# Two gated cross-attention layers with routed experts and LoRA feed-forward

A Trainium2 kernel in raw Bass, and a series of changes to it. Each change is traced through the code, then its result is given.

The kernel keeps 4096 rows resident in `x_res` as eight chunks of four 128-row tiles and runs two attention layers, a routed expert stage with low-rank up and down tables, and a LoRA feed-forward. Each attention layer is a software pipeline over steps j in which every engine handles a different chunk per stage. TensorE does the transposes and matmuls into eight PSUM banks, ScalarE and VectorE evacuate the banks and do the normalisation and softmax work, GpSimd computes the reciprocal square roots and prepares tables, and the sync queue issues the DMAs. The step buffers are rings carved out of a few large SBUF regions, and bank 0 serves both the context transposes and the `mln_s` transposes. All ordering between engines comes from hand-written semaphore increments and `wait_ge` calls.

## The inputs

The reference program's inputs, by name, type and shape:

~~~text
x: float32 [64, 64, 128]
ctx_1024: float32 [64, 64, 128]
g_xattn: float32 [2]
g_ffn: float32 [2]
L0_xattn_Wq: float32 [128, 128]
L0_xattn_bq: float32 [128]
L0_xattn_Wk: float32 [128, 128]
L0_xattn_bk: float32 [128]
L0_xattn_Wv: float32 [128, 128]
L0_xattn_bv: float32 [128]
L0_xattn_Wff: float32 [128, 128]
L0_xattn_bff: float32 [128]
L0_ffn_W_up: float32 [64, 1024]
L0_ffn_A_up: float32 [64, 64, 32]
L0_ffn_B_up: float32 [64, 64, 32]
L0_ffn_scale_up: float32 [1]
L0_ffn_bias_up: float32 [4096]
L0_ffn_W_down: float32 [64, 4096]
L0_ffn_A_down: float32 [64, 32, 64]
L0_ffn_B_down: float32 [64, 32, 64]
L0_ffn_scale_down: float32 [1]
L0_ffn_bias_down: float32 [1024]
L1_xattn_Wq: float32 [128, 128]
L1_xattn_bq: float32 [128]
L1_xattn_Wk: float32 [128, 128]
L1_xattn_bk: float32 [128]
L1_xattn_Wv: float32 [128, 128]
L1_xattn_bv: float32 [128]
L1_ffn_Wg: float32 [4, 128]
L1_ffn_bg: float32 [4]
L1_ffn_Wi: float32 [512, 128]
L1_ffn_Wo: float32 [128, 512]
L1_ffn_A: float32 [4, 4, 128]
L1_ffn_B: float32 [4, 512, 4]
~~~

## The kernel

This version passes the check below. Parts that the changes do not touch are left out, as marked.

~~~python
from contextlib import ExitStack
import concourse.bass as bass
from concourse import mybir
F32 = mybir.dt.float32
BF16 = mybir.dt.bfloat16
U32 = mybir.dt.uint32
I32 = mybir.dt.int32
ALU = mybir.AluOpType
ACT = mybir.ActivationFunctionType
AX_X = mybir.AxisListType.X
ROWS, D = 4096, 128
TILES = ROWS // 128
CHUNK = 4
W = CHUNK * D
CHUNKS = TILES // CHUNK
EXPERTS = 64
EPS = 1e-5
NEWTON = 3
KEEP_UP, KEEP_UP2, KEEP_DOWN, KEEP_DOWN2 = 40, 16, 16, 16
SCALE = float(D) ** -0.5
HIDDEN, FC = 512, 4
LORA_E, LORA_R = 4, 4
LR = LORA_E * LORA_R
PROJ = LORA_E + LR
def spread(ap, axis, n):
    u = ap.unsqueeze(axis)
    shape = list(u.shape)
    shape[axis] = n
    return u.broadcast_to(shape)
def flamingo_kernel(nc, x_in, ctx_in, consts, gates, rows, cols, attn_w, w_up_router, w_down_router,
                    a_up, b_up, a_down, b_down, bias_up, bias_down, wi_t, wo_t, wg_a, lora_b, out):
    with ExitStack() as ctx:
        def sb(name, n, dt=F32, p=128):
            return ctx.enter_context(nc.sbuf_tensor(name, [p, n], dt))
        def sem(name):
            return ctx.enter_context(nc.semaphore(name))
        banks = ctx.enter_context(nc.psum_tensor("banks", [128, 8, 512], F32))
# ... lines 38 to 85 left out
        def step_buf(region, at, n, k):
            return region[:, at + (k % n) * W:at + (k % n) * W + W]
        def ctx_ring(L, k):
            return step_buf(region_h, 4096, 4, k) if L == 0 else step_buf(region_t, 2048, 4, k)
        A = region_a
# ... lines 91 to 131 left out
        H = region_h
# ... lines 133 to 195 left out
        dve_step, pool_step = sem("dve_step"), sem("pool_step")
        block = ctx.enter_context(nc.Block())
        def here(k):
            return 0 <= k < CHUNKS
        ATT_STEPS = [range(CHUNKS + 5), range(CHUNKS + 3)]
        FF_STEPS = range(CHUNKS + 3)
        UP_CASTS = {8: (0,), 9: (1,), 10: (2,), 11: (3, 4), 12: (5, 6, 7)}
        UP_RESTS = {9: (0,), 10: (1,), 12: (2, 3)}
        ATT1_EARLY = {3: 0, 6: 1}
        FF_EARLY = {8: 0, 9: 1}
        SPLIT = 8
        def split_cast(act, n, raw, hm, lo):
            tb, stage = ((0, 0), (1, 0), (0, 1), (0, 2), (1, 1), (1, 2), (0, 3), (1, 3))[n]
            src = raw[:, tb * 2048:(tb + 1) * 2048]
            if stage == 1:
                act.wait_ge(split_pool, tb + 1)
            if stage == 3:
                act.wait_ge(split_pool, tb + 3)
            dst, part = ((hm[tb], slice(0, 128)), (hm[tb], slice(64, 128)), (lo[tb], slice(0, 64)),
                         (lo[tb], slice(0, 64)))[stage]
            act.activation(dst[part, :], src[part, :], ACT.Copy).then_inc(split_act, 1)
        def split_rest(pool, n, raw, hm, lo):
            tb, part = n % 2, slice(0, 128) if n < 2 else slice(0, 64)
            src = raw[part, tb * 2048:(tb + 1) * 2048]
            pool.wait_ge(split_act, (1, 2, 4, 6)[n])
            pool.tensor_tensor(src, src, (hm if n < 2 else lo)[tb][part, :], ALU.subtract
                               ).then_inc(split_pool, 1)
        def x_blocks(t):
            return (x_bd(t).rearrange("p (n x g i) -> p n x g i", n=4, x=2, g=4),
                    xT[:, t * 128:(t + 1) * 128].rearrange("p (n i) -> p n i", n=4))
        def q_out(L, k, eng):
            S = att[L]
            eng.wait_ge(S["q_pe"], k + 1)
            if k >= 2:
                eng.wait_ge(S["s_pe"], k - 1)
            if L == 0:
                eng.tensor_scalar(qT_s(L, k), banks[:, 3, :], bq[L], None, ALU.add).then_inc(S["q"], 1)
            else:
                eng.activation(qT_s(L, k), banks[:, 3, :], ACT.Identity, bias=bq[L]).then_inc(S["q"], 1)
        def linker(eng, step_sem):
            count = [0]
            def link(ins):
                count[0] += 1
                ins.then_inc(step_sem, 1)
                eng.wait_ge(step_sem, count[0])
            return link
        @block.sync
        def _(sp):
# ... lines 244 to 248 left out
            sp.dma_start(w_att[:, :], attn_w).then_inc(weights_in, 16)
            sp.dma_start(gate[:, :], gates.broadcast_to([128, 6])).then_inc(small_in, 16)
            sp.dma_start(row_c[:, :], rows.broadcast_to([128, 260])).then_inc(small_in, 16)
            sp.dma_start(col_c[:, :], cols).then_inc(small_in, 16)
            for k in range(1, CHUNKS):
# ... lines 254 to 257 left out
                if k >= 4:
                    sp.wait_ge(att[0]["u_pe"], k - 3)
                sp.dma_start(ctx_ring(0, k).rearrange("p (t d) -> p t d", t=CHUNK),
                             ctx_in[k * CHUNK:(k + 1) * CHUNK].rearrange("t p d -> p t d")
# ... lines 262 to 267 left out
                if k == 3:
# ... lines 269 to 271 left out
                    sp.dma_start(bias_rows[:, :], bias_down).then_inc(router_in, 16)
            sp.wait_ge(g_pe, 32)
            for tb, table in enumerate((a_down, b_down)):
                for half in range(2):
                    sp.dma_start(raw_dn[64 * half:64 * half + 64, tb * 2048:tb * 2048 + 2048],
                                 table).then_inc(down_raw_in, 16)
            sp.wait_ge(s2_pe, TILES // 2)
            for half in range(2):
                sp.dma_start(wd_bd[64 * half:64 * half + 64, :].rearrange("p (j x e) -> p j x e", j=64, x=2)[:, :, half, :],
                             w_down_router).then_inc(wd_in, 16)
            sp.wait_ge(split_act, SPLIT + 6)
            for k in range(CHUNKS):
                if k >= 4:
                    sp.wait_ge(att[1]["u_pe"], k - 3)
                sp.dma_start(ctx_ring(1, k).rearrange("p (t d) -> p t d", t=CHUNK),
                             ctx_in[k * CHUNK:(k + 1) * CHUNK].rearrange("t p d -> p t d")
                             ).then_inc(ctx_in_sem[k % 4], 16)
                if k == 3:
                    sp.wait_ge(d1_pe, TILES)
                    sp.dma_start(wi_s, wi_t).then_inc(lora_in, 16)
                    sp.dma_start(wo_s, wo_t).then_inc(lora_in, 16)
                    sp.dma_start(wga_s, wg_a).then_inc(lora_in, 16)
                    for i in range(6):
                        sp.dma_start(lb_raw[i * LR:(i + 1) * LR, :], lora_b).then_inc(lora_in, 16)
            for k in range(CHUNKS):
                sp.wait_ge(ff["y"], k + 1)
                sp.dma_start(out[k * CHUNK:(k + 1) * CHUNK].rearrange("t p d -> p t d"),
                             x_res[:, k * W:(k + 1) * W].rearrange("p (t d) -> p t d", t=CHUNK)
                             ).then_inc(stored, 16)
            sp.wait_ge(stored, 16 * CHUNKS)
        @block.gpsimd
        def _(pool):
            link = linker(pool, pool_step)
            chains = [0]
            def rstd_chain(ks, home, done, used):
                n = CHUNK * len(ks)
                m = mv[:, 16 * (chains[0] % 2):16 * (chains[0] % 2) + 2 * n].rearrange("p (t c) -> p t c", c=2)
                var, half = newton[:, 0:n], newton[:, 2 * CHUNK:2 * CHUNK + n]
                y = rstd[:, home:home + n]
                chains[0] += 1
                pool.wait_ge(mv_ready, chains[0])
                if used:
                    pool.wait_ge(*used)
                link(pool.tensor_scalar(var, m[:, :, 1], EPS, None, ALU.add))
                link(pool.tensor_scalar(y.bitcast(I32), var.bitcast(I32), -0.5, float(0x5F3759DF),
                                        ALU.mult, ALU.add))
                for i in range(NEWTON):
                    link(pool.tensor_tensor(half, y, y, ALU.mult))
                    link(pool.tensor_tensor(half, half, var, ALU.mult))
                    link(pool.tensor_scalar(half, half, -0.5, 1.5, ALU.mult, ALU.add))
                    link(pool.tensor_tensor(y, half, y, ALU.mult))
                link(pool.tensor_tensor(half, m[:, :, 0], y, ALU.mult))
                link(pool.tensor_scalar(shift[:, home:home + n], half, -1.0, None, ALU.mult))
                pool.nop().then_inc(done, 1)
            def pair_chain(p, S, before):
                used = (S["ln"], 2 * p - 2) if p >= 2 else (before["ln"], 2 * p + 6) if before else None
                rstd_chain((2 * p, 2 * p + 1), 2 * CHUNK * (p % 2), S["stats"], used)
            def lora_factors(n):
                pick = lambda c: sel[:, c:c + 1].broadcast_to([96, HIDDEN])
                if n == 0:
                    pool.wait_ge(lora_in, 16 * 9)
                    link(pool.tensor_copy(lb_hi, lb_raw))
                elif n == 1:
                    link(pool.tensor_tensor(lb_raw, lb_raw, lb_hi, ALU.subtract))
                elif n == 2:
                    link(pool.tensor_copy(lb_mid, lb_raw))
                elif n == 3:
                    link(pool.tensor_tensor(lb_raw, lb_raw, lb_mid, ALU.subtract))
                    link(pool.tensor_tensor(lb_hi, lb_hi, pick(0), ALU.mult))
                elif n == 4:
                    link(pool.tensor_tensor(lb_mid, lb_mid, pick(1), ALU.mult))
                    link(pool.tensor_tensor(lb_part, lb_raw, pick(2), ALU.mult))
                elif n == 5:
                    link(pool.tensor_tensor(lb_part, lb_part, lb_mid, ALU.add))
                    pool.tensor_tensor(lb_part, lb_part, lb_hi, ALU.add).then_inc(ff["lb"], 1)
                    pool.wait_ge(ff["lb"], 1)
            def attention_step(L, j):
                S, before = att[L], att[0] if L else None
                if L == 0 and j == 0:
                    pair_chain(0, S, before)
                    pool.wait_ge(bias_ready, 2)
                if j % 2 == 0 and here(j + 2) and (L, j) != (1, 0):
                    pair_chain(j // 2 + 1, S, before)
                k = j
                if here(k):
                    pool.wait_ge(S["ln"], k + 1)
                    xk = x_res[:, k * W:(k + 1) * W].rearrange("p (t d) -> p t d", t=CHUNK)
                    pool.tensor_tensor(xk, xk, spread(bias_x[:, L * 128:(L + 1) * 128], 1, CHUNK),
                                       ALU.add).then_inc(S["xb"], 1)
                    pool.wait_ge(S["xb"], k + 1)
                k = j - 3
                if here(k) and L == 0:
                    rstd_chain((k,), CHUNK * (4 + k % 2), m_stats, (m_ln, k - 1) if k >= 2 else None)
                elif L == 1 and j in (6, 7):
                    pair_chain(j - 6, ff, att[1])
                if L == 1 and 3 <= j < 9:
                    lora_factors(j - 3)
                for n in UP_RESTS.get(j, ()) if L == 0 else ():
                    split_rest(pool, n, raw_up, up_hm, up_lo)
                    pool.wait_ge(split_pool, n + 1)
            for tb in range(2):
                link(pool.memset(up_lo[tb][64:128, :], 0.0))
            pool.memset(region_r[:, :], 0.0).then_inc(tables_up, 1)
            pool.wait_ge(tables_up, 1)
            for j in ATT_STEPS[0]:
                attention_step(0, j)
            pool.wait_ge(router_in, 16 * 4)
            link(pool.tensor_scalar(bias_rows[:, :], bias_rows[:, :], tgate[:, 2:3], None, ALU.mult))
            for k in range(CHUNKS):
                pool.wait_ge(m_ln, k + 1)
                xk = x_res[:, k * W:(k + 1) * W].rearrange("p (t d) -> p t d", t=CHUNK)
                pool.tensor_tensor(xk, xk, spread(bias_rows[:, :], 1, CHUNK), ALU.add).then_inc(down_bias, 1)
                pool.wait_ge(down_bias, k + 1)
            pool.wait_ge(m_xt, CHUNKS)
            wd_off = wd_bd.rearrange("p (k j x e) -> p k j x e", k=4, j=16, x=2)
            for t in range(TILES):
                if t == 2:
                    pool.wait_ge(g_pe, 32)
                    pool.memset(shared[:, :], 0.0).then_inc(tables_up, 1)
                    pool.wait_ge(tables_up, 2)
                if t >= 3:
                    pool.wait_ge(s1_pe, t - 2)
                dst, src = x_blocks(t)
                link(pool.tensor_copy(dst[96:128, :, 0, 3, :], src[64:96, :, :]))
                pool.tensor_copy(dst[96:128, :, 1, 3, :], src[96:128, :, :]).then_inc(xbd_pool, 1)
                pool.wait_ge(xbd_pool, t + 1)
                if 20 <= t < 28:
                    if t == 20:
                        pool.wait_ge(s2_pe, TILES // 2)
                    x = t % 2
                    pool.memset(wd_off[64 * x:64 * x + 64, (t - 20) // 2, :, 1 - x, :], 0.0).then_inc(wd_zero, 1)
                    pool.wait_ge(wd_zero, t - 19)
            for part in range(3):
                pool.wait_ge(xbd_ready if part == 0 else s2_pe, TILES)
                v = dn_part[part].rearrange("p (m x i) -> p m x i", m=64, x=2)
                link(pool.memset(v[0:64, :, 1, :], 0.0))
                pool.memset(v[64:128, :, 0, :], 0.0).then_inc(split_zero, 1)
                pool.wait_ge(split_zero, part + 1)
            pool.wait_ge(split_act, SPLIT + 6)
            pool.memset(region_t[:, 0:2048], 0.0).then_inc(split_zero, 1)
            def ff_step(j):
                k = j - 2
                if here(k):
                    for fc in range(FC):
                        part = slice(fc * W, (fc + 1) * W)
                        pool.wait_ge(ff["h2"], FC * k + fc + 1)
                        pool.wait_ge(ff["h1"], FC * k + fc + 1)
                        if k >= 2 and fc == 0:
                            pool.wait_ge(ff["o_pe"], k - 1)
                        pool.tensor_tensor(h_s(k)[:, part], h1_s[:, part], h2_s[:, part], ALU.add).then_inc(ff["h"], 1)
                if j % 2 == 0 and here(j + 4):
                    pair_chain(j // 2 + 2, ff, att[1])
            for t in range(TILES):
# ... lines 425 to 427 left out
                xt = x_res[:, t * 128:(t + 1) * 128]
                pool.tensor_tensor(xt, xt, y_r(t), ALU.add).then_inc(x2, 1)
                if t - 24 in ATT1_EARLY:
                    attention_step(1, ATT1_EARLY[t - 24])
# ... lines 432 to 439 left out
        def _(act):
            def copy(dst, src):
                return act.activation(dst, src, ACT.Copy)
            act.wait_ge(small_in, 48)
            act.activation(tgate[:, :], gate[:, 0:4], ACT.Tanh).then_inc(gates_ready, 1)
            def normalise(dst, k, pairs, stats_sem, done_sem):
                act.wait_ge(stats_sem, k // 2 + 1 if pairs else k + 1)
                for i in range(CHUNK):
                    j = CHUNK * (k % 4 if pairs else 4 + k % 2) + i
                    ins = act.activation(dst[:, i * D:(i + 1) * D], x_res[:, k * W + i * D:k * W + (i + 1) * D],
                                         ACT.Identity, bias=shift[:, j:j + 1], scale=rstd[:, j:j + 1])
                ins.then_inc(done_sem, 1)
            def attention_step(L, j):
                S = att[L]
                if j == 0:
                    if L == 1:
                        act.wait_ge(db_pe, 32)
                    normalise(ln_s(L, 0), 0, True, S["stats"], S["ln"])
                k = j - 3
                if here(k):
                    act.wait_ge(S["pt_pe"], k + 1)
                    if k >= 2:
                        act.wait_ge(S["u_pe"], k - 1)
                    copy(pT_s(L, k), banks[:, 5, :]).then_inc(S["pt"], 1)
                k = j
                if here(k):
                    act.wait_ge(S["ctxT_pe"], k + 1)
                    if k >= 2:
                        act.wait_ge(S["k_pe"], k - 1)
                    copy(ctxT_s(L, k), banks[:, 0, :]).then_inc(S["ctxT"], 1)
                k = j - 2
                if here(k):
                    act.wait_ge(S["sm"], k + 1)
                    if k >= 2:
                        act.wait_ge(S["pt_pe"], k - 1)
                        act.wait_ge(S["x"], k - 1)
                    for i in range(CHUNK):
                        j2 = (k % 2) * CHUNK + i
                        ins = act.activation(prob_s(L, k)[:, i * D:(i + 1) * D], sm_s(L, k)[:, i * D:(i + 1) * D],
                                             ACT.Exp, bias=negm[:, j2:j2 + 1], scale=SCALE,
                                             accum_out=rsum[:, j2:j2 + 1])
                    ins.then_inc(S["prob"], 1)
                k = j - 1
                if here(k):
                    act.wait_ge(S["k_pe"], k + 1)
                    if k >= 2:
                        act.wait_ge(S["s_pe"], k - 1)
                    act.activation(kT_s(L, k), banks[:, 2, :], ACT.Identity, bias=bk[L]).then_inc(S["k"], 1)
                    if L == 1:
                        q_out(L, k, act)
                k = j - 5
                if L == 0 and here(k):
                    act.wait_ge(m_lnT_pe, k + 1)
                    copy(lnT_all[:, k * W:(k + 1) * W], banks[:, 0, :]).then_inc(m_lnT, 1)
                k = j + 1
                if here(k):
                    if k >= 2:
                        act.wait_ge(S["lnT_pe"], k - 1)
                    normalise(ln_s(L, k), k, True, S["stats"], S["ln"])
                k = j - 4
                if L == 0 and here(k):
                    if k >= 2:
                        act.wait_ge(m_lnT_pe, k - 1)
                        act.wait_ge(m_xt, k - 1)
                    normalise(mln_s(k), k, False, m_stats, m_ln)
                for n in UP_CASTS.get(j, ()) if L == 0 else ():
                    if n == 0:
                        act.wait_ge(up_raw_in, 64)
                    split_cast(act, n, raw_up, up_hm, up_lo)
            for j in ATT_STEPS[0]:
                attention_step(0, j)
            act.wait_ge(ru["log_pe"], 3)
            copy(logT_up.rearrange("p (q t n) -> p t q n", q=4, n=4),
                 banks[0:64, 2, :].rearrange("p (t q n) -> p t q n", q=4, n=4)).then_inc(ru["log"], 1)
            act.wait_ge(ru["gap"], 1)
            act.activation(egap[:, :], gap[:, :], ACT.Exp).then_inc(ru["egap"], 1)
            act.wait_ge(ru["oh_pe"], 1)
            copy(oh_up_T[:, 0:512].rearrange("p (s P x) -> p s x P", s=2, x=2),
                 banks[:, 4, :].rearrange("p (s x P) -> p s x P", s=2, x=2)).then_inc(ru["ohT_a"], 1)
            def x_blocks_out(t):
                if t >= 3:
                    act.wait_ge(s1_pe, t - 2)
                if t == 2:
                    act.wait_ge(tables_up, 2)
                dst, src = x_blocks(t)
                for g in range(3):
                    for x in range(2):
                        q = (g // 2) * 2 + x
                        ins = copy(dst[32 * g:32 * g + 32, :, x, g, :], src[32 * q:32 * q + 32, :, :])
                ins.then_inc(xbd_ready, 1)
            act.wait_ge(m_xt, CHUNKS)
            act.wait_ge(tables_up, 1)
            x_blocks_out(0)
            x_blocks_out(1)
            for u in range(0, 32, 2):
                act.wait_ge(g_pe, u + 1)
                if u == 16:
                    act.wait_ge(down_bias, CHUNKS)
                dst = (g_b if u < 16 else g_a)[:, :].rearrange("p (m c) -> p c m", c=64)
                copy(dst[:, 4 * (u % 16):4 * (u % 16) + 4, :],
                     banks[:, 2 * (u % 4):2 * (u % 4) + 2, :].rearrange("p b (c m) -> p (b c) m", c=2)
                     ).then_inc(g_act, 1)
            for j in range(TILES + 4):
                t = j
                if 2 <= t < TILES:
                    x_blocks_out(t)
                t = j - 4
                if t >= 0:
                    act.wait_ge(hb_ready, t + 1)
                    ht = h_all[:, t * 512:(t + 1) * 512]
                    act.activation(ht, ht, ACT.Gelu).then_inc(h_ready, 1)
            act.wait_ge(down_raw_in, 64)
            for part in range(3):
                if part == 0:
                    act.wait_ge(xbd_ready, TILES)
                    act.wait_ge(xbd_pool, TILES)
                else:
                    act.wait_ge(s2_pe, TILES)
                for x in range(2):
                    if part:
                        act.wait_ge(split_dve, 2 * part - 1 + x)
                    raw = raw_dn[64 * x:64 * x + 64, :].rearrange("p (m i) -> p m i", m=64)
                    v = dn_part[part].rearrange("p (m x i) -> p m x i", m=64, x=2)
                    copy(v[64 * x:64 * x + 64, :, x, :], raw).then_inc(split_act, 1)
            act.wait_ge(rd["log_pe"], 1)
            copy(logT_dn, banks[:, 6, 0:256]).then_inc(rd["log"], 1)
            act.wait_ge(rd["gap"], 1)
            act.activation(egap[:, :], gap[:, :], ACT.Exp).then_inc(rd["egap"], 1)
# ... lines 568 to 570 left out
            for k in range(4):
                for v in range(8):
                    act.wait_ge(da_pe, 8 * k + v + 1)
                    dst = a_bd.rearrange("p (m x s o) -> p o s m x", m=64, x=2, s=2)
                    src = banks[:, v % 4, :].rearrange("p (o s m) -> p o s m", o=4, s=2)
                    copy(dst[0:64, 4 * v:4 * v + 4, :, :, 0], src[0:64]).then_inc(da_act, 1)
                for v in range(0, 8, 2):
                    act.wait_ge(db_pe, 8 * k + v + 1)
                    dst = b_nat.rearrange("p (m s o) -> p o s m", m=64, s=2)
                    src = banks[:, v % 4, :].rearrange("p (o s m) -> p o s m", o=4, s=2)
                    copy(dst[:, 4 * v:4 * v + 4, :, :], src).then_inc(db_act, 1)
            def ff_step(j):
                if j == 0:
                    normalise(f_ln(0), 0, True, ff["stats"], ff["ln"])
                k = j
                if here(k):
                    act.wait_ge(ff["lnT_pe"], k + 1)
                    if k >= 3:
                        act.wait_ge(ff["z2_pe"], FC * (k - 2))
                    copy(f_lnT(k), banks[:, 0, :]).then_inc(ff["lnT"], 1)
                k = j - 1
                if here(k):
# ... lines 593 to 622 left out
                if here(k):
                    act.wait_ge(ff["rest"], 2 * k + 2)
                    copy(parts[:, :, 5, :], rest).then_inc(ff["parts"], 1)
                    act.wait_ge(ff["ratio_pe"], k + 1)
                    if k >= 1:
                        act.wait_ge(ff["h2"], FC * k)
                    copy(ratio_T, banks[:, 3, :]).then_inc(ff["ratio"], 1)
                    act.wait_ge(ff["lora_pe"], k + 1)
                    if k >= 2:
                        act.wait_ge(ff["z2_pe"], FC * (k - 1))
                    copy(lora_T(k), banks[0:96, 2, :].bitcast(BF16)).then_inc(ff["lora"], 1)
            for j in ATT_STEPS[1]:
                attention_step(1, j)
# ... lines 636 to 640 left out
        def _(dve):
# ... lines 642 to 644 left out
            def statistics(ks, done, count):
                n = handed[0]
                handed[0] += 1
                stats_of.append((done, count))
                tiles = [k * CHUNK + i for k in ks for i in range(CHUNK)]
                for i, t in enumerate(tiles):
                    ins = dve.bn_stats(stat[:, 6 * i:6 * i + 6], x_res[:, t * D:(t + 1) * D])
                link(ins)
                if n >= 2:
                    dve.wait_ge(*stats_of[n - 2])
                for i in range(len(tiles)):
                    at = 16 * (n % 2) + 2 * i
                    ins = dve.bn_aggr(mv[:, at:at + 2], stat[:, 6 * i:6 * i + 6])
                ins.then_inc(mv_ready, 1)
                dve.wait_ge(mv_ready, n + 1)
            def stats(L, p):
                for k in (2 * p, 2 * p + 1):
                    if L == 0:
                        dve.wait_ge(x_in_sem[k], 16)
                    else:
                        dve.wait_ge(x2, CHUNK * (k + 1))
                statistics((2 * p, 2 * p + 1), att[L]["stats"], p + 1)
            def attention_step(L, j):
                S = att[L]
                if L == 0 and j == 0:
                    stats(0, 0)
                k = j - 5
                if L == 0 and here(k):
                    dve.wait_ge(m_ln, k + 1)
                    for i in range(CHUNK):
                        t = k * CHUNK + i
                        ins = dve.transpose(
                            xT[:, t * 128:(t + 1) * 128].rearrange("p (n b r) -> p b n r", n=4, b=4),
                            mln_s(k)[:, i * 128:(i + 1) * 128])
                    ins.then_inc(m_xt, 1)
                k = j - 2
                if here(k):
                    dve.wait_ge(S["s_pe"], k + 1)
                    if k >= 2:
                        dve.wait_ge(S["prob"], k - 1)
                    dve.tensor_tensor(sm_s(L, k).rearrange("p (t m) -> p t m", t=CHUNK),
                                      banks[:, 4, :].rearrange("p (t m) -> p t m", t=CHUNK),
                                      spread(masks[L], 1, CHUNK), ALU.add).then_inc(S["s_ev"], 1)
                    dve.wait_ge(S["s_ev"], k + 1)
                    if k >= 1:
# ... lines 690 to 692 left out
                    dve.tensor_scalar(negm[:, CHUNK * (k % 2):CHUNK * (k % 2 + 1)], mx[:, :], -SCALE, None,
                                      ALU.mult).then_inc(S["sm"], 1)
                k = j
                if here(k):
                    dve.wait_ge(S["lnT_pe"], k + 1)
                    if k >= 2:
                        dve.wait_ge(S["q_pe"], k - 1)
                    dve.tensor_copy(lnT_s(L, k), banks[:, 1, :]).then_inc(S["lnT"], 1)
                k = j - 3
                if here(k):
                    dve.wait_ge(S["u_pe"], k + 1)
                    if k >= 2:
                        dve.wait_ge(S["o_pe"], k - 1)
                    dve.tensor_copy(uT_s(L, k), banks[:, 6, :]).then_inc(S["u"], 1)
                k = j - 1
                if here(k) and L == 0:
                    q_out(L, k, dve)
                if j % 2 == 0 and here(j + 2) and (L, j) != (1, 0):
                    stats(L, j // 2 + 1)
                if L == 0 and j == 0:
                    dve.wait_ge(gates_ready, 1)
                    dve.wait_ge(vff_pe, 1)
                    link(dve.tensor_tensor(bias_x[:, 0:128], banks[:, 7, 128:256], row_c[:, 0:128], ALU.add))
                    dve.tensor_scalar(w_vff[:, :], banks[:, 7, 0:128], tgate[:, 0:1], None, ALU.mult)
                    dve.tensor_scalar(wout[1], wout[1], tgate[:, 1:2], None, ALU.mult).then_inc(vff_ready, 1)
                    dve.tensor_scalar(bias_x[:, 0:128], bias_x[:, 0:128], tgate[:, 0:1], None,
                                      ALU.mult).then_inc(bias_ready, 1)
                    dve.tensor_scalar(bias_x[:, 128:256], row_c[:, 128:256], tgate[:, 1:2], None,
                                      ALU.mult).then_inc(bias_ready, 1)
                k = j - 3
                if here(k):
# ... lines 724 to 734 left out
                    if L == 0:
                        dve.wait_ge(S["x"], k + 1)
                        statistics((k,), m_stats, k + 1)
                    elif j in (6, 7):
                        dve.wait_ge(S["x"], 2 * (j - 6) + 2)
                        statistics((2 * (j - 6), 2 * (j - 6) + 1), ff["stats"], j - 5)
            dve.wait_ge(small_in, 48)
            dve.tensor_copy(vff_tmp[:, 0:128], spread(bv0[:, 0], 1, 128)).then_inc(bv_ready, 1)
            dve.wait_ge(consts_in, 16)
            dve.tensor_copy(ident_b[:, :], ident).then_inc(ident_b_ready, 1)
            for j in ATT_STEPS[0]:
                attention_step(0, j)
            def route(S, lg, log_bank, oh, copies):
# ... lines 748 to 754 left out
                v = v8[:, :].rearrange("p (q k) -> p q k", k=8)
                dve.tensor_tensor(gap[:, :], v[:, :, 1], v[:, :, 0], ALU.subtract).then_inc(S["gap"], 1)
                dve.wait_ge(S["gap"], 1)
                link(dve.tensor_copy(idx[:, :].rearrange("p (q s) -> p q s", s=2),
# ... lines 759 to 780 left out
            for u in range(1, 32, 2):
                dve.wait_ge(g_pe, u + 1)
                if u == 17:
                    dve.wait_ge(down_bias, CHUNKS)
                dst = (g_b if u < 16 else g_a)[:, :].rearrange("p (m c) -> p c m", c=64)
                dve.tensor_copy(dst[:, 4 * (u % 16):4 * (u % 16) + 4, :],
# ... lines 787 to 944 left out
        def _(pe):
            def tiles4(fn):
                for i in range(CHUNK):
                    ins = fn(slice(i * D, (i + 1) * D))
                return ins
            def keep_clock(n):
                for i in range(n):
                    pe.matmul(banks[:, 7, 0:128], ident_b[:, :], ident_b[:, :], start=True, stop=True)
            def transpose4(bank, src):
                return tiles4(lambda c: pe.transpose(banks[:, bank, c], src[:, c], ident))
            def router_up(k0, k1):
                if k0 == 0:
                    pe.wait_ge(router_in, 16 * 4)
                    pe.wait_ge(att[0]["k"], CHUNKS)
                pe.wait_ge(m_lnT, k1)
                tok = lnT_all.rearrange("p (n r) -> p n r", r=8)
                n = slice(k0 * 64, k1 * 64)
                for r in range(8):
                    ins = pe.matmul(banks[0:64, 2, n], wu[:, r * 64:(r + 1) * 64], tok[:, n, r],
                                    start=(r == 0), stop=(r == 7))
                ins.then_inc(ru["log_pe"], 1)
            def attention_step(L, j):
                S = att[L]
                k = j - 2
                if here(k):
# ... lines 970 to 973 left out
                    tiles4(lambda c: pe.matmul(banks[:, 4, c], qT_s(L, k)[:, c], kT_s(L, k)[:, c],
                                               start=True, stop=True)).then_inc(S["s_pe"], 1)
                k = j - 3
                if here(k):
# ... lines 978 to 982 left out
                if here(k):
                    pe.wait_ge(ctx_in_sem[k % 4], 16 * (2 * L + k // 4 + 1))
                    if k == 0:
                        pe.wait_ge(consts_in, 16)
                    if k >= 1:
                        pe.wait_ge(S["ctxT"], k)
                    if L == 0 and here(k - 6):
                        pe.wait_ge(m_lnT, k - 5)
                    transpose4(0, ctx_ring(L, k)).then_inc(S["ctxT_pe"], 1)
                    pe.wait_ge(S["ln"], k + 1)
                    if k >= 1:
                        pe.wait_ge(S["lnT"], k)
                    transpose4(1, ln_s(L, k)).then_inc(S["lnT_pe"], 1)
                if L == 0 and j == 0:
# ... lines 997 to 1009 left out
                if here(k):
                    pe.wait_ge(S["ctxT"], k + 1)
                    if k >= 1:
                        pe.wait_ge(S["k"], k)
                    pe.matmul(banks[:, 2, :], wk[L], ctxT_s(L, k), start=True, stop=True).then_inc(S["k_pe"], 1)
                    pe.wait_ge(S["lnT"], k + 1)
                    if k >= 1:
                        pe.wait_ge(S["q"], k)
                    pe.matmul(banks[:, 3, :], wq[L], lnT_s(L, k), start=True, stop=True).then_inc(S["q_pe"], 1)
                k = j - 5
                if L == 0 and here(k):
                    pe.wait_ge(m_ln, k + 1)
                    pe.wait_ge(S["ctxT"], min(j + 1, CHUNKS))
                    if k >= 1:
                        pe.wait_ge(m_lnT, k)
                    transpose4(0, mln_s(k)).then_inc(m_lnT_pe, 1)
                k = j - 3
                if here(k):
                    pe.wait_ge(S["u"], k + 1)
                    if L == 0 and k == 0:
                        pe.wait_ge(vff_ready, 1)
                        pe.wait_ge(bias_ready, 2)
                    if k >= 1:
                        pe.wait_ge(S["x"], k)
                    tiles4(lambda c: pe.matmul(banks[:, 7, c], uT_s(L, k)[:, c], wout[L],
                                               start=True, stop=True)).then_inc(S["o_pe"], 1)
                if L == 0 and j == CHUNKS + 1:
                    router_up(0, 4)
                if L == 0 and j == CHUNKS + 3:
                    router_up(4, 6)
            for j in ATT_STEPS[0]:
                attention_step(0, j)
            router_up(6, 8)
            pe.wait_ge(ru["log"], 1)
            for q in range(4):
                ins = pe.transpose(banks[:, 3, q * 64:(q + 1) * 64], logT_up[:, q * 128:(q + 1) * 128], ident[0:64, 0:64])
            ins.then_inc(ru["lgT_pe"], 1)
            pe.wait_ge(att[0]["x"], CHUNKS)
            pe.wait_ge(ident_b_ready, 1)
            keep_clock(KEEP_UP)
# ... lines 1050 to 1067 left out
            pe.wait_ge(ru["pb"], 1)
            pe.wait_ge(tables_up, 1)
            pe.wait_ge(split_act, SPLIT)
            for u in range(32):
                if u >= 4:
                    pe.wait_ge(g_act if u % 2 == 0 else g_dve, (u - 4) // 2 + 1)
                tb = u // 16
                for ci in range(4):
                    col = 4 * (u % 16) + ci
                    for g in range(4):
# ... lines 1078 to 1080 left out
                        ins = pe.matmul(o, up_lo[tb][:, col * 32:(col + 1) * 32], rhs, start=False, stop=True)
                ins.then_inc(g_pe, 1)
            pe.wait_ge(g_act, 16)
            pe.wait_ge(g_dve, 16)
            for j in range(TILES + 1):
                t = j
                if t < TILES:
                    pe.wait_ge(xbd_ready, t + 1)
                    pe.wait_ge(xbd_pool, t + 1)
                    if t >= 3:
# ... lines 1091 to 1237 left out
                    def slot0(fc, k=k, lv=lv):
                        n = FC * k + fc
                        f = slice(fc * 128, (fc + 1) * 128)
                        if n >= 3:
                            pe.wait_ge(ff["h2"], n - 2)
                        pe.matmul(banks[:, 4 + n % 3, :], wi_s[:, f], f_lnT(k), start=True, stop=False)
                        pe.matmul(banks[:, 4 + n % 3, :], lb_part[:, f], lv[:, 0, :], start=False, stop=True,
                                  ).then_inc(ff["z1_pe"], 1)
                    def slot1(fc, k=k, lv=lv):
                        n = FC * k + fc
                        f = slice(fc * 128, (fc + 1) * 128)
                        pe.wait_ge(ff["h1"], n + 1)
                        pe.matmul(banks[:, 4 + n % 3, :], lb_part[:, f], lv[:, 1, :], start=False, stop=True,
                                  skip_group_check=True).then_inc(ff["z2_pe"], 1)
# ... lines 1252 to 1296 left out
def kernel(**inputs):
# ... lines 1298 to 1316 left out
    def t(name):
        return v[name].T
    arrays = {
# ... lines 1320 to 1335 left out
        "bias_down": np.tile(v["L0_ffn_bias_down"].reshape(8, 128), (16, 1)),
# ... lines 1337 to 1343 left out
    for name, a in arrays.items():
        a = np.ascontiguousarray(a)
        feed[f"in_{name}"] = a
        args.append(nc.dram_tensor(f"in_{name}", a.shape, _mybir.dt.from_np(a.dtype), kind="ExternalInput").ap())
    res = nc.dram_tensor("out_x", (TILES, 128, D), _mybir.dt.float32, kind="ExternalOutput").ap()
# ... lines 1349 to 1352 left out
~~~

## The check

Each version is built for the chip and then run in the instruction-level simulator with its race detector on. The run must end, and the outputs must be finite and agree with the reference within bounds. A version can fail by a data race (a PSUM bank conflict among them), a semaphore race, a deadlock, NaN or inf, wrong values, a read of memory that it has not written, or a refusal by the build. The simulator fills memory that was never written with NaN and refuses most reads of bytes that still belong to an earlier tile.

## Change 1, to the kernel above

This one passes the check and is taken as given; some later changes start from it.

~~~diff
--- before.py
+++ after.py
@@ -199,8 +199,8 @@
             return 0 <= k < CHUNKS
         ATT_STEPS = [range(CHUNKS + 5), range(CHUNKS + 3)]
         FF_STEPS = range(CHUNKS + 3)
-        UP_CASTS = {8: (0,), 9: (1,), 10: (2,), 11: (3, 4), 12: (5, 6, 7)}
-        UP_RESTS = {9: (0,), 10: (1,), 12: (2, 3)}
+        UP_CASTS = {5: (0,), 7: (1,), 8: (2,), 9: (3,), 10: (4,), 11: (5,), 12: (6, 7)}
+        UP_RESTS = {6: (0,), 8: (1,), 10: (2,), 12: (3,)}
         ATT1_EARLY = {3: 0, 6: 1}
         FF_EARLY = {8: 0, 9: 1}
         SPLIT = 8
@@ -382,13 +382,12 @@
                 xk = x_res[:, k * W:(k + 1) * W].rearrange("p (t d) -> p t d", t=CHUNK)
                 pool.tensor_tensor(xk, xk, spread(bias_rows[:, :], 1, CHUNK), ALU.add).then_inc(down_bias, 1)
                 pool.wait_ge(down_bias, k + 1)
+            pool.wait_ge(g_pe, 32)
+            pool.memset(shared[:, :], 0.0).then_inc(tables_up, 1)
+            pool.wait_ge(tables_up, 2)
             pool.wait_ge(m_xt, CHUNKS)
             wd_off = wd_bd.rearrange("p (k j x e) -> p k j x e", k=4, j=16, x=2)
             for t in range(TILES):
-                if t == 2:
-                    pool.wait_ge(g_pe, 32)
-                    pool.memset(shared[:, :], 0.0).then_inc(tables_up, 1)
-                    pool.wait_ge(tables_up, 2)
                 if t >= 3:
                     pool.wait_ge(s1_pe, t - 2)
                 dst, src = x_blocks(t)
@@ -455,6 +454,10 @@
                     if L == 1:
                         act.wait_ge(db_pe, 32)
                     normalise(ln_s(L, 0), 0, True, S["stats"], S["ln"])
+                k = j - 5
+                if L == 0 and here(k):
+                    act.wait_ge(m_lnT_pe, k + 1)
+                    copy(lnT_all[:, k * W:(k + 1) * W], banks[:, 0, :]).then_inc(m_lnT, 1)
                 k = j - 3
                 if here(k):
                     act.wait_ge(S["pt_pe"], k + 1)
@@ -487,10 +490,6 @@
                     act.activation(kT_s(L, k), banks[:, 2, :], ACT.Identity, bias=bk[L]).then_inc(S["k"], 1)
                     if L == 1:
                         q_out(L, k, act)
-                k = j - 5
-                if L == 0 and here(k):
-                    act.wait_ge(m_lnT_pe, k + 1)
-                    copy(lnT_all[:, k * W:(k + 1) * W], banks[:, 0, :]).then_inc(m_lnT, 1)
                 k = j + 1
                 if here(k):
                     if k >= 2:
@@ -986,8 +985,8 @@
                         pe.wait_ge(consts_in, 16)
                     if k >= 1:
                         pe.wait_ge(S["ctxT"], k)
-                    if L == 0 and here(k - 6):
-                        pe.wait_ge(m_lnT, k - 5)
+                    if L == 0 and here(k - 5):
+                        pe.wait_ge(m_lnT, k - 4)
                     transpose4(0, ctx_ring(L, k)).then_inc(S["ctxT_pe"], 1)
                     pe.wait_ge(S["ln"], k + 1)
                     if k >= 1:
@@ -1016,13 +1015,6 @@
                     if k >= 1:
                         pe.wait_ge(S["q"], k)
                     pe.matmul(banks[:, 3, :], wq[L], lnT_s(L, k), start=True, stop=True).then_inc(S["q_pe"], 1)
-                k = j - 5
-                if L == 0 and here(k):
-                    pe.wait_ge(m_ln, k + 1)
-                    pe.wait_ge(S["ctxT"], min(j + 1, CHUNKS))
-                    if k >= 1:
-                        pe.wait_ge(m_lnT, k)
-                    transpose4(0, mln_s(k)).then_inc(m_lnT_pe, 1)
                 k = j - 3
                 if here(k):
                     pe.wait_ge(S["u"], k + 1)
@@ -1033,9 +1025,16 @@
                         pe.wait_ge(S["x"], k)
                     tiles4(lambda c: pe.matmul(banks[:, 7, c], uT_s(L, k)[:, c], wout[L],
                                                start=True, stop=True)).then_inc(S["o_pe"], 1)
+                k = j - 4
+                if L == 0 and here(k):
+                    pe.wait_ge(m_ln, k + 1)
+                    pe.wait_ge(S["ctxT"], min(j + 1, CHUNKS))
+                    if k >= 1:
+                        pe.wait_ge(m_lnT, k)
+                    transpose4(0, mln_s(k)).then_inc(m_lnT_pe, 1)
                 if L == 0 and j == CHUNKS + 1:
                     router_up(0, 4)
-                if L == 0 and j == CHUNKS + 3:
+                if L == 0 and j == CHUNKS + 2:
                     router_up(4, 6)
             for j in ATT_STEPS[0]:
                 attention_step(0, j)
~~~

## Change 2, on top of change 1

~~~diff
--- before.py
+++ after.py
@@ -382,12 +382,13 @@
                 xk = x_res[:, k * W:(k + 1) * W].rearrange("p (t d) -> p t d", t=CHUNK)
                 pool.tensor_tensor(xk, xk, spread(bias_rows[:, :], 1, CHUNK), ALU.add).then_inc(down_bias, 1)
                 pool.wait_ge(down_bias, k + 1)
-            pool.wait_ge(g_pe, 32)
-            pool.memset(shared[:, :], 0.0).then_inc(tables_up, 1)
-            pool.wait_ge(tables_up, 2)
             pool.wait_ge(m_xt, CHUNKS)
             wd_off = wd_bd.rearrange("p (k j x e) -> p k j x e", k=4, j=16, x=2)
             for t in range(TILES):
+                if t == 2:
+                    pool.wait_ge(g_pe, 32)
+                    pool.memset(shared[:, :], 0.0).then_inc(tables_up, 1)
+                    pool.wait_ge(tables_up, 2)
                 if t >= 3:
                     pool.wait_ge(s1_pe, t - 2)
                 dst, src = x_blocks(t)
~~~

GpSimd's `g_pe` wait and its `memset` of `shared` move from before the tile loop to iteration `t == 2`. Two things are to be checked: whether the GpSimd copies into `x_bd(0)` and `x_bd(1)` touch no bytes of `shared`, and whether the `tables_up` count of 2 still precedes every access that needs zeroed `shared`, with no circular wait through `g_pe`.

GpSimd's copies for t = 0 and 1 write partitions 96 to 127 at g = 3, after `m_xt` at 8. ScalarE fills g = 0 to 2 of the same tiles in `x_blocks_out(0)` and `x_blocks_out(1)`, ahead of its `g_act` copies, so those tiles are already in use while TensorE's table loop runs. The kernel above clears `shared` after GpSimd's two tiles, writes each tile once, and hands them to TensorE's tile loop. A byte in common would reach TensorE as zero, or race with its read, in that correct kernel, so the copies touch none of `shared`.

ScalarE asks for `tables_up` at 2 before its tile 2, and GpSimd waits for it before its own tile 2 copies. TensorE's tile 2 needs `xbd_ready` and `xbd_pool` at 3, both behind that count. `g_pe` at 32 needs 14 each of `g_act` and `g_dve`, and those need `down_bias` at 8, which GpSimd raised before the loop. TensorE first asks for `xbd_pool` after its table loop, so `g_pe` fills while GpSimd stands at `t == 2`.

Verdict: it passes the check.

Result: the version passed the check.

## Change 3, on top of change 1

This one passes the check and is taken as given; a later change starts from it.

~~~diff
--- before.py
+++ after.py
@@ -199,8 +199,6 @@
             return 0 <= k < CHUNKS
         ATT_STEPS = [range(CHUNKS + 5), range(CHUNKS + 3)]
         FF_STEPS = range(CHUNKS + 3)
-        UP_CASTS = {5: (0,), 7: (1,), 8: (2,), 9: (3,), 10: (4,), 11: (5,), 12: (6, 7)}
-        UP_RESTS = {6: (0,), 8: (1,), 10: (2,), 12: (3,)}
         ATT1_EARLY = {3: 0, 6: 1}
         FF_EARLY = {8: 0, 9: 1}
         SPLIT = 8
@@ -223,15 +221,6 @@
         def x_blocks(t):
             return (x_bd(t).rearrange("p (n x g i) -> p n x g i", n=4, x=2, g=4),
                     xT[:, t * 128:(t + 1) * 128].rearrange("p (n i) -> p n i", n=4))
-        def q_out(L, k, eng):
-            S = att[L]
-            eng.wait_ge(S["q_pe"], k + 1)
-            if k >= 2:
-                eng.wait_ge(S["s_pe"], k - 1)
-            if L == 0:
-                eng.tensor_scalar(qT_s(L, k), banks[:, 3, :], bq[L], None, ALU.add).then_inc(S["q"], 1)
-            else:
-                eng.activation(qT_s(L, k), banks[:, 3, :], ACT.Identity, bias=bq[L]).then_inc(S["q"], 1)
         def linker(eng, step_sem):
             count = [0]
             def link(ins):
@@ -326,25 +315,6 @@
             def pair_chain(p, S, before):
                 used = (S["ln"], 2 * p - 2) if p >= 2 else (before["ln"], 2 * p + 6) if before else None
                 rstd_chain((2 * p, 2 * p + 1), 2 * CHUNK * (p % 2), S["stats"], used)
-            def lora_factors(n):
-                pick = lambda c: sel[:, c:c + 1].broadcast_to([96, HIDDEN])
-                if n == 0:
-                    pool.wait_ge(lora_in, 16 * 9)
-                    link(pool.tensor_copy(lb_hi, lb_raw))
-                elif n == 1:
-                    link(pool.tensor_tensor(lb_raw, lb_raw, lb_hi, ALU.subtract))
-                elif n == 2:
-                    link(pool.tensor_copy(lb_mid, lb_raw))
-                elif n == 3:
-                    link(pool.tensor_tensor(lb_raw, lb_raw, lb_mid, ALU.subtract))
-                    link(pool.tensor_tensor(lb_hi, lb_hi, pick(0), ALU.mult))
-                elif n == 4:
-                    link(pool.tensor_tensor(lb_mid, lb_mid, pick(1), ALU.mult))
-                    link(pool.tensor_tensor(lb_part, lb_raw, pick(2), ALU.mult))
-                elif n == 5:
-                    link(pool.tensor_tensor(lb_part, lb_part, lb_mid, ALU.add))
-                    pool.tensor_tensor(lb_part, lb_part, lb_hi, ALU.add).then_inc(ff["lb"], 1)
-                    pool.wait_ge(ff["lb"], 1)
             def attention_step(L, j):
                 S, before = att[L], att[0] if L else None
                 if L == 0 and j == 0:
@@ -364,9 +334,8 @@
                     rstd_chain((k,), CHUNK * (4 + k % 2), m_stats, (m_ln, k - 1) if k >= 2 else None)
                 elif L == 1 and j in (6, 7):
                     pair_chain(j - 6, ff, att[1])
-                if L == 1 and 3 <= j < 9:
-                    lora_factors(j - 3)
-                for n in UP_RESTS.get(j, ()) if L == 0 else ():
+                if L == 0 and j in (5, 6, 8, 10):
+                    n = (5, 6, 8, 10).index(j)
                     split_rest(pool, n, raw_up, up_hm, up_lo)
                     pool.wait_ge(split_pool, n + 1)
             for tb in range(2):
@@ -488,8 +457,6 @@
                     if k >= 2:
                         act.wait_ge(S["s_pe"], k - 1)
                     act.activation(kT_s(L, k), banks[:, 2, :], ACT.Identity, bias=bk[L]).then_inc(S["k"], 1)
-                    if L == 1:
-                        q_out(L, k, act)
                 k = j + 1
                 if here(k):
                     if k >= 2:
@@ -501,10 +468,10 @@
                         act.wait_ge(m_lnT_pe, k - 1)
                         act.wait_ge(m_xt, k - 1)
                     normalise(mln_s(k), k, False, m_stats, m_ln)
-                for n in UP_CASTS.get(j, ()) if L == 0 else ():
-                    if n == 0:
+                if L == 0 and 4 <= j < 4 + SPLIT:
+                    if j == 4:
                         act.wait_ge(up_raw_in, 64)
-                    split_cast(act, n, raw_up, up_hm, up_lo)
+                    split_cast(act, j - 4, raw_up, up_hm, up_lo)
             for j in ATT_STEPS[0]:
                 attention_step(0, j)
             act.wait_ge(ru["log_pe"], 3)
@@ -663,6 +630,15 @@
                     else:
                         dve.wait_ge(x2, CHUNK * (k + 1))
                 statistics((2 * p, 2 * p + 1), att[L]["stats"], p + 1)
+            def lora_factors():
+                dve.wait_ge(lora_in, 16 * 9)
+                link(dve.tensor_copy(lb_hi, lb_raw))
+                link(dve.tensor_tensor(lb_raw, lb_raw, lb_hi, ALU.subtract))
+                link(dve.tensor_copy(lb_mid, lb_raw))
+                link(dve.tensor_tensor(lb_raw, lb_raw, lb_mid, ALU.subtract))
+                link(dve.tensor_scalar(lb_part, lb_raw, sel[:, 2:3], None, ALU.mult))
+                link(dve.scalar_tensor_tensor(lb_part, lb_mid, sel[:, 1:2], lb_part, ALU.mult, ALU.add))
+                dve.scalar_tensor_tensor(lb_part, lb_hi, sel[:, 0:1], lb_part, ALU.mult, ALU.add).then_inc(ff["lb"], 1)
             def attention_step(L, j):
                 S = att[L]
                 if L == 0 and j == 0:
@@ -704,8 +680,11 @@
                         dve.wait_ge(S["o_pe"], k - 1)
                     dve.tensor_copy(uT_s(L, k), banks[:, 6, :]).then_inc(S["u"], 1)
                 k = j - 1
-                if here(k) and L == 0:
-                    q_out(L, k, dve)
+                if here(k):
+                    dve.wait_ge(S["q_pe"], k + 1)
+                    if k >= 2:
+                        dve.wait_ge(S["s_pe"], k - 1)
+                    dve.tensor_scalar(qT_s(L, k), banks[:, 3, :], bq[L], None, ALU.add).then_inc(S["q"], 1)
                 if j % 2 == 0 and here(j + 2) and (L, j) != (1, 0):
                     stats(L, j // 2 + 1)
                 if L == 0 and j == 0:
@@ -737,6 +716,8 @@
                     elif j in (6, 7):
                         dve.wait_ge(S["x"], 2 * (j - 6) + 2)
                         statistics((2 * (j - 6), 2 * (j - 6) + 1), ff["stats"], j - 5)
+                    elif j == 5:
+                        lora_factors()
             dve.wait_ge(small_in, 48)
             dve.tensor_copy(vff_tmp[:, 0:128], spread(bv0[:, 0], 1, 128)).then_inc(bv_ready, 1)
             dve.wait_ge(consts_in, 16)
~~~

## Change 4, on top of change 2

~~~diff
--- before.py
+++ after.py
@@ -986,8 +986,8 @@
                         pe.wait_ge(consts_in, 16)
                     if k >= 1:
                         pe.wait_ge(S["ctxT"], k)
-                    if L == 0 and here(k - 5):
-                        pe.wait_ge(m_lnT, k - 4)
+                    if L == 0 and here(k - 6):
+                        pe.wait_ge(m_lnT, k - 5)
                     transpose4(0, ctx_ring(L, k)).then_inc(S["ctxT_pe"], 1)
                     pe.wait_ge(S["ln"], k + 1)
                     if k >= 1:
~~~

TensorE's wait before the first layer's context transpose is lowered from `m_lnT` at `k - 4`, from k = 5, to `m_lnT` at `k - 5`, from k = 6. Two things are to be checked: whether bank 0's last `mln_s` transpose is copied into `lnT_all` before `transpose4(0, ctx_ring(L, k))` writes, and whether the remaining waits before that transpose order it after this copy.

ScalarE raises `m_ln` to 1 at the end of its step 4, and TensorE then transposes `mln_s(0)` into bank 0 and raises `m_lnT_pe`. The copy of bank 0 into `lnT_all` for chunk 0 opens ScalarE's step 5, behind `act.wait_ge(m_lnT_pe, k + 1)`. TensorE's next write to bank 0 is `transpose4(0, ctx_ring(L, k))` with k = 5. There `here(k - 6)` is `here(-1)`, which is false, so no `m_lnT` wait is issued, where the version it starts from asked for 1. That transpose can begin while the copy is still waiting or reading.

The waits printed in front of the transpose are `ctx_in_sem` and `ctxT` at 5. The first counts a DMA. The second is met by the `ctxT` copy in ScalarE's step 4, which precedes the `lnT_all` copy and says nothing about it. So TensorE's write and ScalarE's read of bank 0 have no order, on all 128 partitions. The Trainium skill's PSUM page forbids two engines in one bank and quadrant at once, and a colliding read returns wrong data. For k = 6 and 7 the count is also one short, but chunk 5 comes first.

Verdict: it fails with a data race.

Result: the version failed with a data race.

~~~text
PsumBankConflict: PSUM bank conflict (core 0): Activation READ(banks) and the earlier PE WRITE(banks) both use PSUM bank 0, partitions 0-31, and nothing orders them: the earlier instruction is PE instruction #102 and engine Activation is only synchronized with PE instructions through #90. Two engines may not access one 2048-byte PSUM bank within the same 32-partition quadrant at the same time, reads included and whether or not their bytes overlap (here partitions 0-127 on PE and 0-127 on Activation): the bank is one single-ported RAM per partition and the hardware does not arbitrate. On trn2 the NEFF runs to completion and NRT reports TRAINIUM_NC_ERROR_TYPE_PSUM_COLLISION (NRT_EXEC_COMPLETED_WITH_ERR, code 1004), a colliding read can return corrupted data and a colliding Activation or DVE write is mostly dropped; measured for every pairing of a PE write, an Activation read or write and a DVE read or write in one block, clean across quadrants and across banks. Order the two with a semaphore wait, or put them on different banks. (neuron-cc's scheduler fences such pairs, in a pass concourse does not run; Tile serializes the accesses to each PSUM bank.)
[cut]
~~~

## Change 5, on top of change 3

~~~diff
--- before.py
+++ after.py
@@ -482,21 +482,6 @@
             act.wait_ge(ru["oh_pe"], 1)
             copy(oh_up_T[:, 0:512].rearrange("p (s P x) -> p s x P", s=2, x=2),
                  banks[:, 4, :].rearrange("p (s x P) -> p s x P", s=2, x=2)).then_inc(ru["ohT_a"], 1)
-            def x_blocks_out(t):
-                if t >= 3:
-                    act.wait_ge(s1_pe, t - 2)
-                if t == 2:
-                    act.wait_ge(tables_up, 2)
-                dst, src = x_blocks(t)
-                for g in range(3):
-                    for x in range(2):
-                        q = (g // 2) * 2 + x
-                        ins = copy(dst[32 * g:32 * g + 32, :, x, g, :], src[32 * q:32 * q + 32, :, :])
-                ins.then_inc(xbd_ready, 1)
-            act.wait_ge(m_xt, CHUNKS)
-            act.wait_ge(tables_up, 1)
-            x_blocks_out(0)
-            x_blocks_out(1)
             for u in range(0, 32, 2):
                 act.wait_ge(g_pe, u + 1)
                 if u == 16:
@@ -505,10 +490,21 @@
                 copy(dst[:, 4 * (u % 16):4 * (u % 16) + 4, :],
                      banks[:, 2 * (u % 4):2 * (u % 4) + 2, :].rearrange("p b (c m) -> p (b c) m", c=2)
                      ).then_inc(g_act, 1)
+            act.wait_ge(m_xt, CHUNKS)
+            act.wait_ge(tables_up, 1)
             for j in range(TILES + 4):
                 t = j
-                if 2 <= t < TILES:
-                    x_blocks_out(t)
+                if t < TILES:
+                    if t >= 3:
+                        act.wait_ge(s1_pe, t - 2)
+                    if t == 2:
+                        act.wait_ge(tables_up, 2)
+                    dst, src = x_blocks(t)
+                    for g in range(3):
+                        for x in range(2):
+                            q = (g // 2) * 2 + x
+                            ins = copy(dst[32 * g:32 * g + 32, :, x, g, :], src[32 * q:32 * q + 32, :, :])
+                    ins.then_inc(xbd_ready, 1)
                 t = j - 4
                 if t >= 0:
                     act.wait_ge(hb_ready, t + 1)
~~~

ScalarE's block copies for tiles 0 and 1 move behind its `g_act` copies, and `x_blocks_out` is inlined into the tile loop. Two things are to be checked: whether the `g_pe`, `g_act` and `g_dve` exchange can finish without `xbd_ready`, and whether the late copies into `x_bd(0)` and `x_bd(1)` are ordered against, or disjoint from, GpSimd's `memset` of `shared`.

TensorE's unit `u` from 4 on waits for `(u - 4) // 2 + 1` of `g_act` when even and of `g_dve` when odd, so 14 of each cover all 32 units, and then 16 of each are asked for. ScalarE copies even units and VectorE odd ones, each after `g_pe` at `u + 1`. At units 16 and 17 both want `down_bias` at 8, which GpSimd raises before its `g_pe` wait. TensorE asks for `xbd_ready` only after both sixteens, and GpSimd after its tile loop. The exchange finishes without it.

GpSimd clears `shared` once `g_pe` is 32, and ScalarE's tiles 0 and 1, behind its `g_act` copies, have no waits of their own but `m_xt` and `tables_up` at 1, so no semaphore orders the two. In the version it starts from, these copies precede all `g_act` copies on ScalarE's FIFO queue, and so precede that `memset`. They are not rewritten before TensorE consumes them, so bytes inside `shared` would have been zeroed in a correct version. The tiles are therefore disjoint from `shared`. GpSimd's own copies use g = 3 and ScalarE's g = 0 to 2.

Verdict: it passes the check.

Result: the version passed the check.
